# A change to a kernel

A Trainium2 kernel in raw Bass for eight cores. Each change is traced through the code before it is run; then its result is given, and at the end why.

## The kernel

This version passes the check below. Parts that the changes do not touch are left out, as marked.

~~~python
import contextlib
import numpy as np
import concourse.bass as bass
import concourse.mybir as mybir
from concourse.bass_utils import run_bass_kernel_spmd
F32 = mybir.dt.float32
BF16 = mybir.dt.bfloat16
I32 = mybir.dt.int32
AF = mybir.ActivationFunctionType
ALU = mybir.AluOpType
AX = mybir.AxisListType
T, D, FH, HH = 4096, 1024, 4096, 3072
DC = D // 128
FC = FH // 128
HC = HH // 128
S127 = 1.0 / 127.0
EPS = 1e-5
PARAMS = ("ln1w", "ln1b", "ln2w", "ln2b", "tdec", "tfir", "tmk", "tmv", "tmr", "ftmk", "ftmr")
class Arena:
    def __init__(self, sb, cols):
        self.sb, self.cols, self.top = sb, cols, 0
    def f32(self, *shape):
        n = int(np.prod(shape))
        a = (self.top + 7) & ~7
        self.top = a + n
        assert self.top <= self.cols, self.top
        ap = self.sb[:, a:a + n]
        return ap.rearrange("p (a b) -> p a b", a=shape[0]) if len(shape) > 1 else ap
    def bf16(self, *shape):
        n = (int(np.prod(shape)) + 1) // 2
        a = (self.top + 7) & ~7
        self.top = a + n
        assert self.top <= self.cols, self.top
        ap = self.sb[:, a:a + n].bitcast(BF16)
        return ap.rearrange("p (a b) -> p a b", a=shape[0]) if len(shape) > 1 else ap
def build():
    nc = bass.Bass("TRN2", target_bir_lowering=False)
    stack = contextlib.ExitStack()
    def dram(name, shape, dtype, kind="Internal"):
        return nc.dram_tensor(name, shape, dtype, kind=kind).ap()
    IN = "ExternalInput"
# ... lines 42 to 48 left out
    fwv_h = dram("fwv", [FH, D], F32, IN)
    wg_h = dram("wg", [HH, D], I32, IN)
    wu_h = dram("wu", [HH, D], I32, IN)
    wd_h = dram("wd", [D, HH], I32, IN)
    pv_h = {p: dram(p, [D], F32, IN) for p in PARAMS}
    out_h = dram("out", [T, D], F32, "ExternalOutput")
# ... lines 55 to 58 left out
    s_tm = dram("s_tm", [T, D], F32)
    fk2_fm = dram("fk2_fm", [FH, T], BF16)
    sfr_tm = dram("sfr_tm", [T, D], BF16)
    y1_tm = dram("y1_tm", [T, D], F32)
    y1_fm = dram("y1_fm", [D, T], BF16)
    wg_bf = dram("wg_bf", [HH, D], BF16)
    wu_bf = dram("wu_bf", [HH, D], BF16)
    wd_bf = dram("wd_bf", [D, HH], BF16)
    h_fm = dram("h_fm", [HH, T], BF16)
    COLS = 52224
    sb = stack.enter_context(nc.sbuf_tensor("arena", [128, COLS], F32))
    ps = stack.enter_context(nc.psum_tensor("psum", [128, 8, 512], F32))
    bank = [ps[:, b, :] for b in range(8)]
    def sem(name):
        return stack.enter_context(nc.semaphore(name))
    def sems(name, n):
        return [sem(f"{name}{j}") for j in range(n)]
    ar = Arena(sb, COLS)
    ident = ar.f32(128)
    P = {p: ar.f32(DC) for p in PARAMS}
    dw = ar.f32(DC)
    eu = ar.f32(DC)
    mhalf = ar.f32(8)
    epsb = ar.f32(1)
    stat2 = [ar.f32(32) for _ in range(2)]
    base = ar.top
# ... lines 85 to 88 left out
    dq_in = sem("dq_in")
    dq_out = sem("dq_out")
    def stage_end(e, k):
        e.drain().then_inc(bar, 1)
        e.wait_ge(bar, 5 * k)
    def ln_act(e, st, xa, dump, n, own, own0, red, redv, pl, pl0):
        for q in range(n):
            ins = e.activation(dump[:, q, :], xa[:, q, :], AF.Square, accum_out=st[:, 4 + q:5 + q])
        ins.then_inc(own, 1)
        e.wait_ge(red, redv)
        e.activation(st[:, 8:8 + n], st[:, 0:n], AF.Identity, scale=1.0 / D).then_inc(own, 1)
        e.wait_ge(own, own0 + 2)
        e.activation(st[:, 12:12 + n], st[:, 8:8 + n], AF.Square).then_inc(own, 1)
        e.activation(st[:, 28:28 + n], st[:, 4:4 + n], AF.Identity, scale=1.0 / D,
                     bias=epsb).then_inc(own, 1)
        e.wait_ge(pl, pl0 + 1)
        e.activation(st[:, 12:12 + n], st[:, 8:8 + n], AF.Identity, scale=-1.0).then_inc(own, 1)
    def ln_pool(e, st, n, own, own0, act, act0):
        e.wait_ge(act, act0 + 4)
        e.tensor_tensor(st[:, 16:16 + n], st[:, 28:28 + n], st[:, 12:12 + n],
                        ALU.subtract).then_inc(own, 1)
        e.wait_ge(own, own0 + 1)
        e.tensor_scalar(st[:, 16:16 + n], st[:, 16:16 + n], 1e-6, None, ALU.max).then_inc(own, 1)
        e.wait_ge(own, own0 + 2)
        e.tensor_tensor(st[:, 20:20 + n], st[:, 16:16 + n], mhalf[:, 0:n], ALU.pow).then_inc(own, 1)
        e.wait_ge(own, own0 + 3)
        e.wait_ge(act, act0 + 5)
        e.tensor_tensor(st[:, 24:24 + n], st[:, 12:12 + n], st[:, 20:20 + n],
                        ALU.mult).then_inc(own, 1)
    def ln_apply(e, st, xa, na, n, pl, plv):
        e.wait_ge(pl, plv)
        for q in range(n):
            ins = e.activation(na[:, q, :], xa[:, q, :], AF.Identity, bias=st[:, 24 + q:25 + q],
                               scale=st[:, 20 + q:21 + q])
        return ins
    def ini_gpsimd(e):
# ... lines 125 to 130 left out
        e.memset(stat2[0], 0.0).then_inc(ini_pool, 1)
        e.memset(stat2[1], 0.0).then_inc(ini_pool, 1)
        for p in PARAMS:
            e.dma_start(P[p], pv_h[p].rearrange("(c p) -> p c", p=128),
                        allow_slow_non_contiguous=True).then_inc(ini_par, 16)
        e.wait_ge(ini_pool, 6)
    def ini_scalar(e):
        e.wait_ge(ini_par, 16 * len(PARAMS))
        e.wait_ge(ini_pool, 6)
        e.activation(dw, P["tdec"], AF.Exp).then_inc(ini_act, 1)
        e.wait_ge(ini_act, 1)
        e.activation(dw, dw, AF.Exp, scale=-1.0).then_inc(ini_act, 1)
        e.activation(eu, P["tfir"], AF.Exp).then_inc(ini_act, 1)
    wstg = ar.bf16(3072)
# ... lines 145 to 159 left out
    NA = T // 512
    def a_sync(e):
        for i in range(NA):
            if i >= 2:
                e.wait_ge(A_ap, i - 1)
            e.dma_start(x_t2[i % 2], x_h[512 * i:512 * i + 512, :].rearrange(
                "(q p) d -> p q d", p=128)).then_inc(A_x[i % 2], 16)
    def a_gpsimd(e):
# ... lines 168 to 170 left out
        jobs = [(wg_h, wg_bf, c) for c in range(HC)] + [(wu_h, wu_bf, c) for c in range(HC)]
        jobs += [(wd_h, wd_bf, c) for c in range(DC)]
        n = len(jobs) // NA
        for i in range(NA):
# ... lines 175 to 177 left out
            for j in range(n * i, n * i + n):
                src, dst, c = jobs[j]
                w = src.shape[1]
                if j >= 1:
                    e.wait_ge(dq_out, 16 * j)
                e.dma_start(wstg[:, 0:w], src[c * 128:c * 128 + 128, :]).then_inc(dq_in, 16)
                e.wait_ge(dq_in, 16 * j + 16)
                e.dma_start(dst[c * 128:c * 128 + 128, :], wstg[:, 0:w]).then_inc(dq_out, 16)
        e.wait_ge(dq_out, 16 * len(jobs))
        stage_end(e, 1)
    def a_vector(e):
        for i in range(NA):
            st, x_t = stat2[i % 2], x_t2[i % 2]
            if i == 0:
                e.wait_ge(ini_pool, 6)
                e.wait_ge(A_zero, 1)
                e.wait_ge(ini_par, 16 * len(PARAMS))
            e.wait_ge(A_x[i % 2], 16 * (i // 2) + 16)
            if i >= 2:
                e.wait_ge(A_ap, i - 1)
            for q in range(4):
                ins = e.reduce_sum(st[:, q:q + 1], x_t[:, q, :], AX.X)
            ins.then_inc(A_red, 1)
            for dc in range(DC):
                e.wait_ge(A_ev, 8 * i + dc + 1)
                if 8 * i + dc >= 1:
                    e.wait_ge(A_mx, 8 * i + dc)
                if i >= 1:
                    e.wait_ge(A_cy, i)
                e.scalar_tensor_tensor(dnc, xn[:, dc, 1:513], 1.0, xn[:, dc, 0:512], ALU.mult,
                                       ALU.subtract).then_inc(A_dn, 1)
                e.wait_ge(A_dn, 8 * i + dc + 1)
                if i >= 2:
                    e.wait_ge(A_mm, 6 * (i - 1))
                for p in "kvr":
                    ins = e.scalar_tensor_tensor(
                        m2[p][i % 2][:, dc, :], dnc, P["tm" + p][:, dc:dc + 1],
                        xn[:, dc, 0:512], ALU.mult, ALU.add)
                ins.then_inc(A_mx, 1)
            if i >= 1:
                a_evac(e, i - 1)
        a_evac(e, NA - 1)
        stage_end(e, 1)
# ... lines 221 to 299 left out
    ar.top = base
# ... lines 301 to 308 left out
    def b_sync(e):
        stage_end(e, 1)
        for j in range(DC):
            if j >= 2:
                e.wait_ge(B_y, j - 1)
            for p, b in (("k", kb2), ("v", vb2), ("r", rb2)):
                e.dma_start(b[j % 2], fm[p][j * 128:j * 128 + 128, :]).then_inc(B_in[p][j % 2], 16)
        stage_end(e, 2)
    def b_gpsimd(e):
        e.memset(Abuf[:, 0:1], 0.0).then_inc(B_zero, 1)
        e.memset(Bbuf[:, 0:1], 0.0).then_inc(B_zero, 1)
        stage_end(e, 2)
# ... lines 321 to 378 left out
    def b_tensor(e):
        stage_end(e, 2)
    ar.top = base
# ... lines 382 to 389 left out
    fkst = ar.bf16(FC, 256)
    relu_t = ar.f32(1024)
# ... lines 392 to 397 left out
    C_zero, C_mk, C_re, C_sq, C_fo = sem("C_zero"), sem("C_mk"), sem("C_re"), sem("C_sq"), sem("C_fo")
    C_mr, C_sg, C_ro = sem("C_mr"), sem("C_sg"), sem("C_ro")
    NC = T // 256
# ... lines 401 to 527 left out
    def c_scalar(e):
        for i in range(NC):
# ... lines 530 to 541 left out
            for dc in range(DC):
# ... lines 543 to 547 left out
                e.activation(xn2[:, dc, 1:257], bank[dc][:, 0:256], AF.Identity,
                             bias=P["ln2b"][:, dc:dc + 1],
                             scale=P["ln2w"][:, dc:dc + 1]).then_inc(C_ev, 1)
        c_square(e, NC - 1)
        e.wait_ge(C_fo, 16 * NC)
        e.wait_ge(C_ro, 16 * NC)
        e.wait_ge(C_so, 16 * NC)
        stage_end(e, 3)
    def c_square(e, i):
        t0 = 256 * i
        if i >= 1:
            e.wait_ge(C_fo, 16 * i)
        for g in range(8):
            e.wait_ge(C_re, 8 * i + g + 1)
            e.activation(fkst[:, 4 * g:4 * g + 4, :].rearrange("p a b -> p (a b)"), relu_t,
                         AF.Square).then_inc(C_sq, 1)
        e.wait_ge(C_sq, 8 * i + 8)
        e.dma_start(fk2_fm.rearrange("(c p) t -> p c t", p=128)[:, :, t0:t0 + 256],
                    fkst).then_inc(C_fo, 16)
        if i >= 1:
            e.wait_ge(C_ro, 16 * i)
        for q in range(2):
            for oh in range(2):
                e.wait_ge(C_mr, 4 * i + 2 * q + oh + 1)
                e.activation(sfrst[:, q, oh * 512:oh * 512 + 512], bank[2 * q + oh],
                             AF.Sigmoid).then_inc(C_sg, 1)
# ... lines 574 to 576 left out
    ar.top = base
    fwv_sb = ar.bf16(FC, 1024)
    fk2c2 = [ar.bf16(FC, 512) for _ in range(2)]
    sfrc = ar.bf16(4, 1024)
    scc, y1p, y1t = ar.f32(4, 1024), ar.f32(4, 1024), ar.f32(4, 1024)
    y1f = ar.bf16(DC, 512)
    D_w, D_f, D_r, D_s = sem("D_w"), sems("D_f", 2), sem("D_r"), sem("D_s")
    D_mm, D_v, D_red, D_act, D_pl, D_ap = (sem("D_" + n) for n in ("mm", "v", "red", "act", "pl", "ap"))
    D_to, D_tp, D_ev, D_fo = sem("D_to"), sem("D_tp"), sem("D_ev"), sem("D_fo")
    ND = T // 512
    def d_sync(e):
        for i in range(ND):
            t0 = 512 * i
            if i >= 2:
                e.wait_ge(D_mm, 4 * (i - 1))
            e.dma_start(fk2c2[i % 2], fk2_fm.rearrange("(c p) t -> p c t", p=128)[:, :, t0:t0 + 512]
                        ).then_inc(D_f[i % 2], 16)
            if i >= 1:
                e.wait_ge(D_v, 16 * i)
            e.dma_start(sfrc, sfr_tm[t0:t0 + 512, :].rearrange("(q p) d -> p q d", p=128)
                        ).then_inc(D_r, 16)
            e.dma_start(scc, s_tm[t0:t0 + 512, :].rearrange("(q p) d -> p q d", p=128)
                        ).then_inc(D_s, 16)
        stage_end(e, 4)
    def d_gpsimd(e):
        e.dma_start(fwv_sb, fwv_h.rearrange("(c p) o -> p c o", p=128)).then_inc(D_w, 16)
        for i in range(ND):
            ln_pool(e, stat2[i % 2], 4, D_pl, 4 * i, D_act, 5 * i)
        stage_end(e, 4)
    def d_tensor(e):
        for i in range(ND):
            if i == 0:
                e.wait_ge(D_w, 16)
            e.wait_ge(D_f[i % 2], 16 * (i // 2) + 16)
            for q in range(4):
                if i >= 1:
                    e.wait_ge(D_ev, 8 * (i - 1) + 2 * q + 2)
                for oh in range(2):
                    for fc in range(FC):
                        ins = e.matmul(bank[2 * q + oh], fk2c2[i % 2][:, fc, q * 128:q * 128 + 128],
                                       fwv_sb[:, fc, oh * 512:oh * 512 + 512], start=(fc == 0),
                                       stop=(fc == FC - 1))
                ins.then_inc(D_mm, 1)
            e.wait_ge(D_ap, i + 1)
            for dc in range(DC):
                for q in range(4):
                    ins = e.transpose(bank[dc][:, q * 128:q * 128 + 128],
                                      y1t[:, q, dc * 128:dc * 128 + 128], ident)
                ins.then_inc(D_tp, 1)
        stage_end(e, 4)
    def d_vector(e):
        for i in range(ND):
            st = stat2[i % 2]
            e.wait_ge(D_r, 16 * i + 16)
            e.wait_ge(D_s, 16 * i + 16)
            if i >= 1:
                e.wait_ge(D_ap, i)
            for q in range(4):
                e.wait_ge(D_mm, 4 * i + q + 1)
                for oh in range(2):
                    o = slice(oh * 512, oh * 512 + 512)
                    e.scalar_tensor_tensor(y1p[:, q, o], bank[2 * q + oh], 1.0, sfrc[:, q, o],
                                           ALU.mult, ALU.mult).then_inc(D_v, 1)
                    e.wait_ge(D_v, 16 * i + 4 * q + 2 * oh + 1)
                    e.scalar_tensor_tensor(y1p[:, q, o], y1p[:, q, o], 1.0, scc[:, q, o],
                                           ALU.mult, ALU.add).then_inc(D_v, 1)
            e.wait_ge(D_v, 16 * i + 16)
            for q in range(4):
                ins = e.reduce_sum(st[:, q:q + 1], y1p[:, q, :], AX.X)
            ins.then_inc(D_red, 1)
        stage_end(e, 4)
    def d_scalar(e):
        for i in range(ND):
            t0, st = 512 * i, stat2[i % 2]
            e.wait_ge(D_v, 16 * i + 16)
            if i >= 1:
                e.wait_ge(D_tp, 8 * i)
                e.wait_ge(D_to, 16 * i)
                e.wait_ge(D_ap, i)
            ln_act(e, st, y1p, y1t, 4, D_act, 5 * i, D_red, i + 1, D_pl, 4 * i)
            ln_apply(e, st, y1p, y1t, 4, D_pl, 4 * i + 4).then_inc(D_ap, 1)
            e.wait_ge(D_ap, i + 1)
            e.dma_start(y1_tm[t0:t0 + 512, :].rearrange("(q p) d -> p q d", p=128),
                        y1t).then_inc(D_to, 16)
            if i >= 1:
                e.wait_ge(D_fo, 16 * i)
            for dc in range(DC):
                e.wait_ge(D_tp, 8 * i + dc + 1)
                e.activation(y1f[:, dc, :], bank[dc], AF.Copy).then_inc(D_ev, 1)
            e.wait_ge(D_ev, 8 * i + 8)
            e.dma_start(y1_fm.rearrange("(c p) t -> p c t", p=128)[:, :, t0:t0 + 512],
                        y1f).then_inc(D_fo, 16)
        e.wait_ge(D_to, 16 * ND)
        e.wait_ge(D_fo, 16 * ND)
        stage_end(e, 4)
    ar.top = base
    wgT, wuT = ar.bf16(DC, 3072), ar.bf16(DC, 3072)
    y1fc2 = [ar.bf16(DC, 512) for _ in range(2)]
    sgb = ar.bf16(HC, 512)
    hb2 = [ar.bf16(HC, 512) for _ in range(2)]
    E_w, E_y, E_mm, E_sg, E_h, E_o = sem("E_w"), sems("E_y", 2), sem("E_mm"), sem("E_sg"), sem("E_h"), sems("E_o", 2)
    def e_sync(e):
        for i in range(ND):
            if i >= 2:
                e.wait_ge(E_mm, 24 * (i - 1))
            e.dma_start(y1fc2[i % 2], y1_fm.rearrange("(c p) t -> p c t", p=128)[
                :, :, 512 * i:512 * i + 512]).then_inc(E_y[i % 2], 16)
        stage_end(e, 5)
    def e_gpsimd(e):
        stage_end(e, 5)
    def e_tensor(e):
        for i in range(ND):
            if i == 0:
                e.wait_ge(E_w, 16 * 16)
            e.wait_ge(E_y[i % 2], 16 * (i // 2) + 16)
            for g in range(12):
                n = 12 * i + g
                if n >= 2:
                    e.wait_ge(E_h, n - 1)
                for w in range(2):
                    for j in range(2):
                        hc = 2 * g + j
                        for kc in range(DC):
                            ins = e.matmul(bank[4 * (n % 2) + 2 * w + j],
                                           (wgT, wuT)[w][:, kc, hc * 128:hc * 128 + 128],
                                           y1fc2[i % 2][:, kc, :], start=(kc == 0),
                                           stop=(kc == DC - 1))
                    ins.then_inc(E_mm, 1)
        stage_end(e, 5)
    def e_scalar(e):
        for w_bf, w_t in ((wg_bf, wgT), (wu_bf, wuT)):
            for c in range(DC):
                e.dma_start_transpose(w_t[:, c, :], w_bf[:, c * 128:c * 128 + 128]).then_inc(E_w, 16)
        for i in range(ND):
            if i >= 1:
                e.wait_ge(E_h, 12 * i)
            for g in range(12):
                n = 12 * i + g
                e.wait_ge(E_mm, 2 * n + 1)
                for j in range(2):
                    ins = e.activation(sgb[:, 2 * g + j, :], bank[4 * (n % 2) + j], AF.Silu,
                                       scale=S127)
                ins.then_inc(E_sg, 1)
            e.wait_ge(E_h, 12 * i + 12)
            e.dma_start(h_fm.rearrange("(c p) t -> p c t", p=128)[:, :, 512 * i:512 * i + 512],
                        hb2[i % 2]).then_inc(E_o[i % 2], 16)
        e.wait_ge(E_o[0], 16 * ND // 2)
        e.wait_ge(E_o[1], 16 * ND // 2)
        stage_end(e, 5)
    def e_vector(e):
        for i in range(ND):
            if i >= 2:
                e.wait_ge(E_o[i % 2], 16 * (i // 2))
            for g in range(12):
                n = 12 * i + g
                e.wait_ge(E_mm, 2 * n + 2)
                e.wait_ge(E_sg, n + 1)
                for j in range(2):
                    ins = e.scalar_tensor_tensor(
                        hb2[i % 2][:, 2 * g + j, :], bank[4 * (n % 2) + 2 + j], 1.0,
                        sgb[:, 2 * g + j, :], ALU.mult, ALU.mult)
                ins.then_inc(E_h, 1)
        stage_end(e, 5)
    ar.top = base
    wdT = ar.bf16(HC, 1024)
    hc2 = [ar.bf16(HC, 512) for _ in range(2)]
    y1tc, y2p = ar.f32(4, 1024), ar.f32(4, 1024)
    F_w, F_h, F_y = sem("F_w"), sems("F_h", 2), sem("F_y")
    F_mm, F_v, F_red, F_act, F_pl, F_ap, F_o = (
        sem("F_" + n) for n in ("mm", "v", "red", "act", "pl", "ap", "o"))
    def f_sync(e):
        for i in range(ND):
            t0 = 512 * i
            if i >= 2:
                e.wait_ge(F_mm, 2 * (i - 1))
            e.dma_start(hc2[i % 2], h_fm.rearrange("(c p) t -> p c t", p=128)[:, :, t0:t0 + 512]
                        ).then_inc(F_h[i % 2], 16)
            if i >= 1:
                e.wait_ge(F_o, 16 * i)
            e.dma_start(y1tc, y1_tm[t0:t0 + 512, :].rearrange("(q p) d -> p q d", p=128)
                        ).then_inc(F_y, 16)
            e.wait_ge(F_ap, i + 1)
            e.dma_start(out_h[t0:t0 + 512, :].rearrange("(q p) d -> p q d", p=128),
                        y1tc).then_inc(F_o, 16)
        e.wait_ge(F_o, 16 * ND)
    def f_gpsimd(e):
        for i in range(ND):
            ln_pool(e, stat2[i % 2], 4, F_pl, 4 * i, F_act, 5 * i)
    def f_tensor(e):
        for i in range(ND):
            if i == 0:
                e.wait_ge(F_w, 16 * HC)
            e.wait_ge(F_h[i % 2], 16 * (i // 2) + 16)
            for b in range(2):
                if i >= 1:
                    e.wait_ge(F_v, 8 * (i - 1) + 4 * b + 4)
                for q in (2 * b, 2 * b + 1):
                    for oh in range(2):
                        for hc in range(HC):
                            ins = e.matmul(bank[2 * q + oh],
                                           hc2[i % 2][:, hc, q * 128:q * 128 + 128],
                                           wdT[:, hc, oh * 512:oh * 512 + 512], start=(hc == 0),
                                           stop=(hc == HC - 1))
                ins.then_inc(F_mm, 1)
    def f_vector(e):
        for i in range(ND):
            st = stat2[i % 2]
            e.wait_ge(F_y, 16 * i + 16)
            if i >= 1:
                e.wait_ge(F_ap, i)
            for q in range(4):
                e.wait_ge(F_mm, 2 * i + q // 2 + 1)
                for oh in range(2):
                    o = slice(oh * 512, oh * 512 + 512)
                    e.scalar_tensor_tensor(y2p[:, q, o], bank[2 * q + oh], S127 * S127,
                                           y1tc[:, q, o], ALU.mult, ALU.add).then_inc(F_v, 1)
            e.wait_ge(F_v, 8 * i + 8)
            for q in range(4):
                ins = e.reduce_sum(st[:, q:q + 1], y2p[:, q, :], AX.X)
            ins.then_inc(F_red, 1)
    def f_scalar(e):
        for c in range(HC):
            e.dma_start_transpose(wdT[:, c, :], wd_bf[:, c * 128:c * 128 + 128]).then_inc(F_w, 16)
        for i in range(ND):
            st = stat2[i % 2]
            e.wait_ge(F_v, 8 * i + 8)
            if i >= 1:
                e.wait_ge(F_o, 16 * i)
                e.wait_ge(F_ap, i)
            ln_act(e, st, y2p, y1tc, 4, F_act, 5 * i, F_red, i + 1, F_pl, 4 * i)
            ln_apply(e, st, y2p, y1tc, 4, F_pl, 4 * i + 4).then_inc(F_ap, 1)
    with nc.Block() as blk:
        @blk.sync
        def _(e):
            a_sync(e)
            b_sync(e)
            c_sync(e)
            d_sync(e)
            e_sync(e)
            f_sync(e)
        @blk.gpsimd
        def _(e):
            ini_gpsimd(e)
            a_gpsimd(e)
            b_gpsimd(e)
            c_gpsimd(e)
            d_gpsimd(e)
            e_gpsimd(e)
            f_gpsimd(e)
        @blk.tensor
        def _(e):
            a_tensor(e)
            b_tensor(e)
            c_tensor(e)
            d_tensor(e)
            e_tensor(e)
            f_tensor(e)
        @blk.vector
        def _(e):
            a_vector(e)
            b_vector(e)
            c_vector(e)
            d_vector(e)
            e_vector(e)
            f_vector(e)
        @blk.scalar
        def _(e):
            ini_scalar(e)
            a_scalar(e)
            b_scalar(e)
            c_scalar(e)
            d_scalar(e)
            e_scalar(e)
            f_scalar(e)
    stack.close()
    return nc
_IN_MAP = {
# ... lines 854 to 862 left out
def kernel(**inputs):
    nc = build()
    shared = {}
    for k, src in _IN_MAP.items():
# ... lines 867 to 869 left out
        shared[k] = a
# ... lines 871 to 879 left out
~~~

## The check

Each version is built for the chip and then run in the instruction-level simulator with its race detector on. The run must end, and the outputs must be finite and agree with the reference within bounds. A version can fail by a data race, a semaphore race, a deadlock, NaN or inf, wrong values, a read of memory that it has not written, or a refusal by the build. The simulator fills memory that was never written with NaN and refuses most reads of bytes that still belong to an earlier tile. The race detector takes semaphore waits and drains, with what follows from them, as order. Queue order serves between TensorE's matmuls and transposes, except in the row-tile case below; on another engine it does not order a compute instruction's write after an earlier compute instruction's read, whatever the distance. It also counts as data races, when nothing orders them, two engines on one PSUM bank and 32-partition quadrant, reads included; two matmuls from different row tiles of one tiling mode into one bank and quadrant; and two Pool instructions in which different Q7 cores both read or both write the same 16 partitions, the cores being counted from each operand's start partition. A wait on an engine's compute instruction covers its earlier compute instructions. Most reads of SBUF or PSUM bytes last written under another tensor's name are refused, padding included.

## Change 1, to the kernel above

~~~diff
--- before.py
+++ after.py
@@ -47,9 +47,9 @@
     fwk_h = dram("fwk", [D, FH], F32, IN)
     fwr_h = dram("fwr", [D, D], F32, IN)
     fwv_h = dram("fwv", [FH, D], F32, IN)
-    wg_h = dram("wg", [HH, D], I32, IN)
-    wu_h = dram("wu", [HH, D], I32, IN)
-    wd_h = dram("wd", [D, HH], I32, IN)
+    wg_h = dram("wg", [D, HH], I32, IN)
+    wu_h = dram("wu", [D, HH], I32, IN)
+    wd_h = dram("wd", [HH, D], I32, IN)
     pv_h = {p: dram(p, [D], F32, IN) for p in PARAMS}
     out_h = dram("out", [T, D], F32, "ExternalOutput")
     k_fm = dram("k_fm", [D, T], F32)
@@ -57,14 +57,10 @@
     r_fm = dram("r_fm", [D, T], F32)
     y_fm = dram("y_fm", [D, T], BF16)
     s_tm = dram("s_tm", [T, D], F32)
-    fk2_fm = dram("fk2_fm", [FH, T], BF16)
+    fk2_d = dram("fk2_d", [T // 256, 128, 2, FC, 128], BF16)
     sfr_tm = dram("sfr_tm", [T, D], BF16)
     y1_tm = dram("y1_tm", [T, D], F32)
-    y1_fm = dram("y1_fm", [D, T], BF16)
-    wg_bf = dram("wg_bf", [HH, D], BF16)
-    wu_bf = dram("wu_bf", [HH, D], BF16)
-    wd_bf = dram("wd_bf", [D, HH], BF16)
-    h_fm = dram("h_fm", [HH, T], BF16)
+    y1_fm = dram("y1_fm", [T // 128, 128, DC, 128], BF16)
     COLS = 52224
     sb = stack.enter_context(nc.sbuf_tensor("arena", [128, COLS], F32))
     ps = stack.enter_context(nc.psum_tensor("psum", [128, 8, 512], F32))
@@ -81,13 +77,12 @@
     mhalf = ar.f32(8)
     epsb = ar.f32(1)
     stat2 = [ar.f32(32) for _ in range(2)]
+    ar_bst = ar.f32(64)
     base = ar.top
     ini_pool = sem("ini_pool")
     ini_par = sem("ini_par")
     ini_act = sem("ini_act")
     bar = sem("bar")
-    dq_in = sem("dq_in")
-    dq_out = sem("dq_out")
     def stage_end(e, k):
         e.drain().then_inc(bar, 1)
         e.wait_ge(bar, 5 * k)
@@ -141,7 +136,6 @@
         e.wait_ge(ini_act, 1)
         e.activation(dw, dw, AF.Exp, scale=-1.0).then_inc(ini_act, 1)
         e.activation(eu, P["tfir"], AF.Exp).then_inc(ini_act, 1)
-    wstg = ar.bf16(3072)
     wk_sb, wv_sb, wr_sb = (ar.bf16(DC, 1024) for _ in range(3))
     x_t2 = [ar.f32(4, 1024) for _ in range(2)]
     n_t = ar.f32(4, 1024)
@@ -168,22 +162,10 @@
         for p, h in (("k", wk_h), ("v", wv_h), ("r", wr_h)):
             e.dma_start(w_sb[p], h.rearrange("(c p) o -> p c o", p=128)).then_inc(A_w[p], 16)
         e.memset(xn[:, :, 0:1], 0.0).then_inc(A_zero, 1)
-        jobs = [(wg_h, wg_bf, c) for c in range(HC)] + [(wu_h, wu_bf, c) for c in range(HC)]
-        jobs += [(wd_h, wd_bf, c) for c in range(DC)]
-        n = len(jobs) // NA
         for i in range(NA):
             ln_pool(e, stat2[i % 2], 4, A_pl, 4 * i, A_act, 5 * i)
             e.wait_ge(A_mx, 8 * i + 8)
             e.tensor_copy(xn[:, :, 0:1], xn[:, :, 512:513]).then_inc(A_cy, 1)
-            for j in range(n * i, n * i + n):
-                src, dst, c = jobs[j]
-                w = src.shape[1]
-                if j >= 1:
-                    e.wait_ge(dq_out, 16 * j)
-                e.dma_start(wstg[:, 0:w], src[c * 128:c * 128 + 128, :]).then_inc(dq_in, 16)
-                e.wait_ge(dq_in, 16 * j + 16)
-                e.dma_start(dst[c * 128:c * 128 + 128, :], wstg[:, 0:w]).then_inc(dq_out, 16)
-        e.wait_ge(dq_out, 16 * len(jobs))
         stage_end(e, 1)
     def a_vector(e):
         for i in range(NA):
@@ -387,7 +369,7 @@
     dn2 = ar.f32(256)
     m2k2 = [ar.bf16(DC, 256) for _ in range(2)]
     m2r2 = [ar.bf16(DC, 256) for _ in range(2)]
-    fkst = ar.bf16(FC, 256)
+    fkst = ar.bf16(2, FC * 128).rearrange("p q (c t) -> p q c t", c=FC)
     relu_t = ar.f32(1024)
     sfrst = ar.bf16(2, 1024)
     C_x, C_y = sems("C_x", 2), sems("C_y", 2)
@@ -559,11 +541,11 @@
             e.wait_ge(C_fo, 16 * i)
         for g in range(8):
             e.wait_ge(C_re, 8 * i + g + 1)
-            e.activation(fkst[:, 4 * g:4 * g + 4, :].rearrange("p a b -> p (a b)"), relu_t,
+            e.activation(fkst[:, :, 4 * g:4 * g + 4, :].rearrange("p q c t -> p c q t"),
+                         relu_t.rearrange("p (c q t) -> p c q t", c=4, q=2),
                          AF.Square).then_inc(C_sq, 1)
         e.wait_ge(C_sq, 8 * i + 8)
-        e.dma_start(fk2_fm.rearrange("(c p) t -> p c t", p=128)[:, :, t0:t0 + 256],
-                    fkst).then_inc(C_fo, 16)
+        e.dma_start(fk2_d[i], fkst).then_inc(C_fo, 16)
         if i >= 1:
             e.wait_ge(C_ro, 16 * i)
         for q in range(2):
@@ -574,280 +556,319 @@
         e.wait_ge(C_sg, 4 * i + 4)
         e.dma_start(sfr_tm[t0:t0 + 256, :].rearrange("(q p) d -> p q d", p=128),
                     sfrst).then_inc(C_ro, 16)
-    ar.top = base
-    fwv_sb = ar.bf16(FC, 1024)
-    fk2c2 = [ar.bf16(FC, 512) for _ in range(2)]
-    sfrc = ar.bf16(4, 1024)
-    scc, y1p, y1t = ar.f32(4, 1024), ar.f32(4, 1024), ar.f32(4, 1024)
-    y1f = ar.bf16(DC, 512)
-    D_w, D_f, D_r, D_s = sem("D_w"), sems("D_f", 2), sem("D_r"), sem("D_s")
-    D_mm, D_v, D_red, D_act, D_pl, D_ap = (sem("D_" + n) for n in ("mm", "v", "red", "act", "pl", "ap"))
-    D_to, D_tp, D_ev, D_fo = sem("D_to"), sem("D_tp"), sem("D_ev"), sem("D_fo")
-    ND = T // 512
-    def d_sync(e):
-        for i in range(ND):
-            t0 = 512 * i
-            if i >= 2:
-                e.wait_ge(D_mm, 4 * (i - 1))
-            e.dma_start(fk2c2[i % 2], fk2_fm.rearrange("(c p) t -> p c t", p=128)[:, :, t0:t0 + 512]
-                        ).then_inc(D_f[i % 2], 16)
-            if i >= 1:
-                e.wait_ge(D_v, 16 * i)
-            e.dma_start(sfrc, sfr_tm[t0:t0 + 512, :].rearrange("(q p) d -> p q d", p=128)
-                        ).then_inc(D_r, 16)
-            e.dma_start(scc, s_tm[t0:t0 + 512, :].rearrange("(q p) d -> p q d", p=128)
-                        ).then_inc(D_s, 16)
-        stage_end(e, 4)
-    def d_gpsimd(e):
-        e.dma_start(fwv_sb, fwv_h.rearrange("(c p) o -> p c o", p=128)).then_inc(D_w, 16)
-        for i in range(ND):
-            ln_pool(e, stat2[i % 2], 4, D_pl, 4 * i, D_act, 5 * i)
-        stage_end(e, 4)
-    def d_tensor(e):
-        for i in range(ND):
-            if i == 0:
-                e.wait_ge(D_w, 16)
-            e.wait_ge(D_f[i % 2], 16 * (i // 2) + 16)
-            for q in range(4):
-                if i >= 1:
-                    e.wait_ge(D_ev, 8 * (i - 1) + 2 * q + 2)
+    def cols(c0, n):
+        return sb[:, c0:c0 + n]
+    def f32v(c0, *shape):
+        n = int(np.prod(shape))
+        ap = cols(c0, n)
+        return ap.rearrange("p (a b) -> p a b", a=shape[0]) if len(shape) > 1 else ap
+    def bf16v(c0, *shape):
+        n = int(np.prod(shape)) // 2
+        ap = cols(c0, n).bitcast(BF16)
+        if len(shape) == 2:
+            return ap.rearrange("p (a b) -> p a b", a=shape[0])
+        if len(shape) == 3:
+            return ap.rearrange("p (a b c) -> p a b c", a=shape[0], b=shape[1])
+        return ap
+    R0 = (base + 15) & ~15
+    FV0 = R0
+    WG0, WU0 = FV0 + 16384, FV0 + 16384 + 12288
+    X0 = WU0 + 12288
+    assert X0 + 10240 <= COLS
+    fwv_sb = bf16v(FV0, FC, 1024)
+    wg_sb, wu_sb = bf16v(WG0, DC, 3072), bf16v(WU0, DC, 3072)
+    fkq = [bf16v(X0 + 2048 * j, FC, 128) for j in range(2)]
+    sq = [f32v(X0 + 4096 + 1024 * j, 1024) for j in range(2)]
+    sfq = [bf16v(X0 + 6144 + 512 * j, 1024) for j in range(2)]
+    y1q = [f32v(X0 + 7168 + 1024 * j, 1024) for j in range(2)]
+    y1s = [bf16v(X0 + 9216 + 512 * j, DC, 128) for j in range(2)]
+    bst = [ar_bst[:, 16 * j:16 * j + 12] for j in range(2)]
+    agg = [ar_bst[:, 32 + 8 * j:34 + 8 * j] for j in range(2)]
+    rstd = [ar_bst[:, 48 + 8 * j:49 + 8 * j] for j in range(2)]
+    NP = 8
+    P_w = sems("P_w", NP)
+    P_f, P_s, P_r = sems("P_f", 2), sems("P_s", 2), sems("P_r", 2)
+    P_mm, P_v, P_pl, P_ap, P_tp, P_ev = (sem("P_" + n) for n in ("mm", "v", "pl", "ap", "tp", "ev"))
+    P_to, P_fo = sems("P_to", 2), sems("P_fo", 2)
+    G_w = {w: sem("G_w" + w) for w in "gud"}
+    NQ = T // 128
+    def p_sync(e):
+        for q in range(NQ):
+            s, r = q % 2, slice(128 * q, 128 * q + 128)
+            if q >= 2:
+                e.wait_ge(P_mm, 2 * (q - 1))
+            e.dma_start(fkq[s], fk2_d[q // 2, :, q % 2, :, :]).then_inc(P_f[s], 16)
+            if q >= 2:
+                e.wait_ge(P_v, 5 * (q - 1))
+            e.dma_start(sfq[s], sfr_tm[r, :]).then_inc(P_r[s], 16)
+            e.dma_start(sq[s], s_tm[r, :]).then_inc(P_s[s], 16)
+    def p_gpsimd(e):
+        for c in range(NP):
+            n = FC // NP
+            e.dma_start(fwv_sb[:, n * c:n * c + n, :],
+                        fwv_h.rearrange("(c p) o -> p c o", p=128)[:, n * c:n * c + n, :]
+                        ).then_inc(P_w[c], 16)
+        e.dma_start(wg_sb, wg_h.rearrange("(c p) o -> p c o", p=128)).then_inc(G_w["g"], 16)
+        e.dma_start(wu_sb, wu_h.rearrange("(c p) o -> p c o", p=128)).then_inc(G_w["u"], 16)
+        for q in range(NQ):
+            s = q % 2
+            e.wait_ge(P_v, 5 * q + 5)
+            if q >= 2:
+                e.wait_ge(P_ap, q - 1)
+            e.tensor_scalar(rstd[s], agg[s][:, 1:2], EPS, -0.5, ALU.add, ALU.pow).then_inc(P_pl, 1)
+    def p_tensor(e):
+        n = FC // NP
+        for c in range(NP):
+            e.wait_ge(P_w[c], 16)
+            for q in range(2):
+                if c == 0:
+                    e.wait_ge(P_f[q], 16)
                 for oh in range(2):
-                    for fc in range(FC):
-                        ins = e.matmul(bank[2 * q + oh], fk2c2[i % 2][:, fc, q * 128:q * 128 + 128],
+                    for fc in range(n * c, n * c + n):
+                        ins = e.matmul(bank[2 * q + oh], fkq[q][:, fc, :],
                                        fwv_sb[:, fc, oh * 512:oh * 512 + 512], start=(fc == 0),
                                        stop=(fc == FC - 1))
-                ins.then_inc(D_mm, 1)
-            e.wait_ge(D_ap, i + 1)
-            for dc in range(DC):
-                for q in range(4):
-                    ins = e.transpose(bank[dc][:, q * 128:q * 128 + 128],
-                                      y1t[:, q, dc * 128:dc * 128 + 128], ident)
-                ins.then_inc(D_tp, 1)
-        stage_end(e, 4)
-    def d_vector(e):
-        for i in range(ND):
-            st = stat2[i % 2]
-            e.wait_ge(D_r, 16 * i + 16)
-            e.wait_ge(D_s, 16 * i + 16)
-            if i >= 1:
-                e.wait_ge(D_ap, i)
-            for q in range(4):
-                e.wait_ge(D_mm, 4 * i + q + 1)
-                for oh in range(2):
-                    o = slice(oh * 512, oh * 512 + 512)
-                    e.scalar_tensor_tensor(y1p[:, q, o], bank[2 * q + oh], 1.0, sfrc[:, q, o],
-                                           ALU.mult, ALU.mult).then_inc(D_v, 1)
-                    e.wait_ge(D_v, 16 * i + 4 * q + 2 * oh + 1)
-                    e.scalar_tensor_tensor(y1p[:, q, o], y1p[:, q, o], 1.0, scc[:, q, o],
-                                           ALU.mult, ALU.add).then_inc(D_v, 1)
-            e.wait_ge(D_v, 16 * i + 16)
-            for q in range(4):
-                ins = e.reduce_sum(st[:, q:q + 1], y1p[:, q, :], AX.X)
-            ins.then_inc(D_red, 1)
-        stage_end(e, 4)
-    def d_scalar(e):
-        for i in range(ND):
-            t0, st = 512 * i, stat2[i % 2]
-            e.wait_ge(D_v, 16 * i + 16)
-            if i >= 1:
-                e.wait_ge(D_tp, 8 * i)
-                e.wait_ge(D_to, 16 * i)
-                e.wait_ge(D_ap, i)
-            ln_act(e, st, y1p, y1t, 4, D_act, 5 * i, D_red, i + 1, D_pl, 4 * i)
-            ln_apply(e, st, y1p, y1t, 4, D_pl, 4 * i + 4).then_inc(D_ap, 1)
-            e.wait_ge(D_ap, i + 1)
-            e.dma_start(y1_tm[t0:t0 + 512, :].rearrange("(q p) d -> p q d", p=128),
-                        y1t).then_inc(D_to, 16)
-            if i >= 1:
-                e.wait_ge(D_fo, 16 * i)
-            for dc in range(DC):
-                e.wait_ge(D_tp, 8 * i + dc + 1)
-                e.activation(y1f[:, dc, :], bank[dc], AF.Copy).then_inc(D_ev, 1)
-            e.wait_ge(D_ev, 8 * i + 8)
-            e.dma_start(y1_fm.rearrange("(c p) t -> p c t", p=128)[:, :, t0:t0 + 512],
-                        y1f).then_inc(D_fo, 16)
-        e.wait_ge(D_to, 16 * ND)
-        e.wait_ge(D_fo, 16 * ND)
-        stage_end(e, 4)
-    ar.top = base
-    wgT, wuT = ar.bf16(DC, 3072), ar.bf16(DC, 3072)
-    y1fc2 = [ar.bf16(DC, 512) for _ in range(2)]
-    sgb = ar.bf16(HC, 512)
-    hb2 = [ar.bf16(HC, 512) for _ in range(2)]
-    E_w, E_y, E_mm, E_sg, E_h, E_o = sem("E_w"), sems("E_y", 2), sem("E_mm"), sem("E_sg"), sem("E_h"), sems("E_o", 2)
-    def e_sync(e):
-        for i in range(ND):
-            if i >= 2:
-                e.wait_ge(E_mm, 24 * (i - 1))
-            e.dma_start(y1fc2[i % 2], y1_fm.rearrange("(c p) t -> p c t", p=128)[
-                :, :, 512 * i:512 * i + 512]).then_inc(E_y[i % 2], 16)
-        stage_end(e, 5)
-    def e_gpsimd(e):
-        stage_end(e, 5)
-    def e_tensor(e):
-        for i in range(ND):
-            if i == 0:
-                e.wait_ge(E_w, 16 * 16)
-            e.wait_ge(E_y[i % 2], 16 * (i // 2) + 16)
-            for g in range(12):
-                n = 12 * i + g
-                if n >= 2:
-                    e.wait_ge(E_h, n - 1)
-                for w in range(2):
-                    for j in range(2):
-                        hc = 2 * g + j
-                        for kc in range(DC):
-                            ins = e.matmul(bank[4 * (n % 2) + 2 * w + j],
-                                           (wgT, wuT)[w][:, kc, hc * 128:hc * 128 + 128],
-                                           y1fc2[i % 2][:, kc, :], start=(kc == 0),
-                                           stop=(kc == DC - 1))
-                    ins.then_inc(E_mm, 1)
-        stage_end(e, 5)
-    def e_scalar(e):
-        for w_bf, w_t in ((wg_bf, wgT), (wu_bf, wuT)):
-            for c in range(DC):
-                e.dma_start_transpose(w_t[:, c, :], w_bf[:, c * 128:c * 128 + 128]).then_inc(E_w, 16)
-        for i in range(ND):
-            if i >= 1:
-                e.wait_ge(E_h, 12 * i)
-            for g in range(12):
-                n = 12 * i + g
-                e.wait_ge(E_mm, 2 * n + 1)
-                for j in range(2):
-                    ins = e.activation(sgb[:, 2 * g + j, :], bank[4 * (n % 2) + j], AF.Silu,
-                                       scale=S127)
-                ins.then_inc(E_sg, 1)
-            e.wait_ge(E_h, 12 * i + 12)
-            e.dma_start(h_fm.rearrange("(c p) t -> p c t", p=128)[:, :, 512 * i:512 * i + 512],
-                        hb2[i % 2]).then_inc(E_o[i % 2], 16)
-        e.wait_ge(E_o[0], 16 * ND // 2)
-        e.wait_ge(E_o[1], 16 * ND // 2)
-        stage_end(e, 5)
-    def e_vector(e):
-        for i in range(ND):
-            if i >= 2:
-                e.wait_ge(E_o[i % 2], 16 * (i // 2))
-            for g in range(12):
-                n = 12 * i + g
-                e.wait_ge(E_mm, 2 * n + 2)
-                e.wait_ge(E_sg, n + 1)
-                for j in range(2):
-                    ins = e.scalar_tensor_tensor(
-                        hb2[i % 2][:, 2 * g + j, :], bank[4 * (n % 2) + 2 + j], 1.0,
-                        sgb[:, 2 * g + j, :], ALU.mult, ALU.mult)
-                ins.then_inc(E_h, 1)
-        stage_end(e, 5)
-    ar.top = base
-    wdT = ar.bf16(HC, 1024)
-    hc2 = [ar.bf16(HC, 512) for _ in range(2)]
-    y1tc, y2p = ar.f32(4, 1024), ar.f32(4, 1024)
-    F_w, F_h, F_y = sem("F_w"), sems("F_h", 2), sem("F_y")
-    F_mm, F_v, F_red, F_act, F_pl, F_ap, F_o = (
-        sem("F_" + n) for n in ("mm", "v", "red", "act", "pl", "ap", "o"))
-    def f_sync(e):
-        for i in range(ND):
-            t0 = 512 * i
-            if i >= 2:
-                e.wait_ge(F_mm, 2 * (i - 1))
-            e.dma_start(hc2[i % 2], h_fm.rearrange("(c p) t -> p c t", p=128)[:, :, t0:t0 + 512]
-                        ).then_inc(F_h[i % 2], 16)
-            if i >= 1:
-                e.wait_ge(F_o, 16 * i)
-            e.dma_start(y1tc, y1_tm[t0:t0 + 512, :].rearrange("(q p) d -> p q d", p=128)
-                        ).then_inc(F_y, 16)
-            e.wait_ge(F_ap, i + 1)
-            e.dma_start(out_h[t0:t0 + 512, :].rearrange("(q p) d -> p q d", p=128),
-                        y1tc).then_inc(F_o, 16)
-        e.wait_ge(F_o, 16 * ND)
-    def f_gpsimd(e):
-        for i in range(ND):
-            ln_pool(e, stat2[i % 2], 4, F_pl, 4 * i, F_act, 5 * i)
-    def f_tensor(e):
-        for i in range(ND):
-            if i == 0:
-                e.wait_ge(F_w, 16 * HC)
-            e.wait_ge(F_h[i % 2], 16 * (i // 2) + 16)
-            for b in range(2):
-                if i >= 1:
-                    e.wait_ge(F_v, 8 * (i - 1) + 4 * b + 4)
-                for q in (2 * b, 2 * b + 1):
+                    if c == NP - 1:
+                        ins.then_inc(P_mm, 1)
+        p_transpose(e, 0)
+        for q in range(2, NQ):
+            s = q % 2
+            e.wait_ge(P_f[s], 16 * (q // 2) + 16)
+            for oh in range(2):
+                e.wait_ge(P_v, 5 * (q - 2) + oh + 1)
+                for fc in range(FC):
+                    ins = e.matmul(bank[2 * s + oh], fkq[s][:, fc, :],
+                                   fwv_sb[:, fc, oh * 512:oh * 512 + 512], start=(fc == 0),
+                                   stop=(fc == FC - 1))
+                ins.then_inc(P_mm, 1)
+            p_transpose(e, q - 1)
+        p_transpose(e, NQ - 1)
+    def p_transpose(e, q):
+        s = q % 2
+        e.wait_ge(P_ap, q + 1)
+        for h in range(2):
+            if q >= 2:
+                e.wait_ge(P_ev, 2 * (q - 2) + h + 1)
+            for j in range(4):
+                dc = 4 * h + j
+                ins = e.transpose(bank[4 + 2 * s + h][:, j * 128:j * 128 + 128],
+                                  y1q[s][:, dc * 128:dc * 128 + 128], ident)
+            ins.then_inc(P_tp, 1)
+    def p_vector(e):
+        for q in range(NQ):
+            s = q % 2
+            e.wait_ge(P_r[s], 16 * (q // 2) + 16)
+            e.wait_ge(P_s[s], 16 * (q // 2) + 16)
+            if q >= 2:
+                e.wait_ge(P_to[s], 16 * (q // 2))
+                e.wait_ge(P_tp, 2 * (q - 1))
+            for oh in range(2):
+                o = slice(oh * 512, oh * 512 + 512)
+                e.wait_ge(P_mm, 2 * q + oh + 1)
+                e.scalar_tensor_tensor(y1q[s][:, o], bank[2 * s + oh], 1.0, sfq[s][:, o], ALU.mult,
+                                       ALU.mult).then_inc(P_v, 1)
+            e.wait_ge(P_v, 5 * q + 2)
+            e.scalar_tensor_tensor(y1q[s], y1q[s], 1.0, sq[s], ALU.mult, ALU.add).then_inc(P_v, 1)
+            ln_stats(e, y1q[s], s, P_v, 5 * q + 3)
+            e.wait_ge(P_pl, q + 1)
+            e.tensor_scalar(y1q[s], y1q[s], agg[s][:, 0:1], rstd[s], ALU.subtract,
+                            ALU.mult).then_inc(P_ap, 1)
+    def ln_stats(e, y, s, own, own0):
+        e.wait_ge(own, own0)
+        e.bn_stats(bst[s][:, 0:6], y[:, 0:512])
+        e.bn_stats(bst[s][:, 6:12], y[:, 512:1024]).then_inc(own, 1)
+        e.wait_ge(own, own0 + 1)
+        e.bn_aggr(agg[s], bst[s]).then_inc(own, 1)
+    def p_scalar(e):
+        for q in range(NQ):
+            s = q % 2
+            e.wait_ge(P_ap, q + 1)
+            e.dma_start(y1_tm[128 * q:128 * q + 128, :], y1q[s]).then_inc(P_to[s], 16)
+            if q >= 2:
+                e.wait_ge(P_fo[s], 16 * (q // 2))
+            for h in range(2):
+                e.wait_ge(P_tp, 2 * q + h + 1)
+                e.activation(y1s[s][:, 4 * h:4 * h + 4, :].rearrange("p a b -> p (a b)"),
+                             bank[4 + 2 * s + h], AF.Copy).then_inc(P_ev, 1)
+            e.wait_ge(P_ev, 2 * q + 2)
+            e.dma_start(y1_fm[q], y1s[s]).then_inc(P_fo[s], 16)
+    NG = T // 256
+    wd_sb = bf16v(FV0, HC, 1024)
+    hb = [bf16v(FV0 + 12288, HC, 256), bf16v(X0 + 2048, HC, 256)]
+    sg = [bf16v(FV0 + 15360 + 256 * j, 512) for j in range(3)]
+    yf = [bf16v(X0 + 1024 * j, 2, DC, 128) for j in range(2)]
+    yt = [[f32v(X0 + 5120 + 2048 * j + 1024 * q, 1024) for q in range(2)] for j in range(2)]
+    G_y, G_t, G_o = sems("G_y", 2), sems("G_t", 2), sems("G_o", 2)
+    G_gu, G_sg, G_h, G_dn, G_v, G_pl, G_ap = (
+        sem("G_" + n) for n in ("gu", "sg", "h", "dn", "v", "pl", "ap"))
+    def g_load_y(e, i):
+        if i >= 2:
+            e.wait_ge(G_gu, 24 * (i - 1))
+        for q in range(2):
+            e.dma_start(yf[i % 2][:, q, :, :], y1_fm[2 * i + q]).then_inc(G_y[i % 2], 16)
+    def g_load_t(e, i):
+        if i >= 2:
+            e.wait_ge(G_o[i % 2], 32 * (i // 2))
+        for q in range(2):
+            r = 256 * i + 128 * q
+            e.dma_start(yt[i % 2][q], y1_tm[r:r + 128, :]).then_inc(G_t[i % 2], 16)
+    def g_out(e, i):
+        for q in range(2):
+            r = 256 * i + 128 * q
+            e.wait_ge(G_ap, 2 * i + q + 1)
+            e.dma_start(out_h[r:r + 128, :], yt[i % 2][q]).then_inc(G_o[i % 2], 16)
+    def g_sync(e):
+        e.wait_ge(P_fo[0], 16 * 2)
+        e.wait_ge(P_fo[1], 16 * 2)
+        e.wait_ge(P_mm, 2 * (NQ - 1))
+        g_load_y(e, 0)
+        g_load_y(e, 1)
+        e.wait_ge(P_tp, 2 * NQ)
+        for s in range(2):
+            e.wait_ge(P_fo[s], 16 * (NQ // 2))
+            e.wait_ge(P_to[s], 16 * (NQ // 2))
+        g_load_t(e, 0)
+        g_load_t(e, 1)
+        for i in range(2, NG + 2):
+            if i < NG:
+                g_load_y(e, i)
+            g_out(e, i - 2)
+            if i < NG:
+                g_load_t(e, i)
+        for s in range(2):
+            e.wait_ge(G_o[s], 32 * (NG // 2))
+    def g_gpsimd(e):
+        e.wait_ge(P_mm, 2 * NQ)
+        e.dma_start(wd_sb, wd_h.rearrange("(c p) o -> p c o", p=128)).then_inc(G_w["d"], 16)
+        for q in range(2 * NG):
+            s = q % 2
+            e.wait_ge(G_v, 4 * q + 4)
+            if q >= 2:
+                e.wait_ge(G_ap, q - 1)
+            e.tensor_scalar(rstd[s], agg[s][:, 1:2], EPS, -0.5, ALU.add, ALU.pow).then_inc(G_pl, 1)
+    def g_tensor(e):
+        for i in range(NG + 1):
+            if i < NG:
+                if i == 0:
+                    e.wait_ge(G_w["g"], 16)
+                    e.wait_ge(G_w["u"], 16)
+                    e.wait_ge(P_v, 5 * NQ)
+                e.wait_ge(G_y[i % 2], 32 * (i // 2) + 32)
+                for g in range(12):
+                    n = 12 * i + g
+                    if n >= 2:
+                        e.wait_ge(G_h, n - 1)
+                    for w in range(2):
+                        for j in range(2):
+                            hc = 2 * g + j
+                            for kc in range(DC):
+                                ins = e.matmul(bank[2 * (n % 2) + w][:, 256 * j:256 * j + 256],
+                                               (wg_sb, wu_sb)[w][:, kc, hc * 128:hc * 128 + 128],
+                                               yf[i % 2][:, :, kc, :], start=(kc == 0),
+                                               stop=(kc == DC - 1))
+                        ins.then_inc(G_gu, 1)
+            if i >= 1:
+                if i == 1:
+                    e.wait_ge(G_w["d"], 16)
+                    e.wait_ge(P_ev, 2 * NQ)
+                e.wait_ge(G_h, 12 * i)
+                for q in range(2):
                     for oh in range(2):
+                        if i >= 2:
+                            e.wait_ge(G_v, 8 * (i - 2) + 4 * q + oh + 1)
                         for hc in range(HC):
-                            ins = e.matmul(bank[2 * q + oh],
-                                           hc2[i % 2][:, hc, q * 128:q * 128 + 128],
-                                           wdT[:, hc, oh * 512:oh * 512 + 512], start=(hc == 0),
+                            ins = e.matmul(bank[4 + 2 * q + oh],
+                                           hb[(i - 1) % 2][:, hc, q * 128:q * 128 + 128],
+                                           wd_sb[:, hc, oh * 512:oh * 512 + 512], start=(hc == 0),
                                            stop=(hc == HC - 1))
-                ins.then_inc(F_mm, 1)
-    def f_vector(e):
-        for i in range(ND):
-            st = stat2[i % 2]
-            e.wait_ge(F_y, 16 * i + 16)
-            if i >= 1:
-                e.wait_ge(F_ap, i)
-            for q in range(4):
-                e.wait_ge(F_mm, 2 * i + q // 2 + 1)
-                for oh in range(2):
-                    o = slice(oh * 512, oh * 512 + 512)
-                    e.scalar_tensor_tensor(y2p[:, q, o], bank[2 * q + oh], S127 * S127,
-                                           y1tc[:, q, o], ALU.mult, ALU.add).then_inc(F_v, 1)
-            e.wait_ge(F_v, 8 * i + 8)
-            for q in range(4):
-                ins = e.reduce_sum(st[:, q:q + 1], y2p[:, q, :], AX.X)
-            ins.then_inc(F_red, 1)
-    def f_scalar(e):
-        for c in range(HC):
-            e.dma_start_transpose(wdT[:, c, :], wd_bf[:, c * 128:c * 128 + 128]).then_inc(F_w, 16)
-        for i in range(ND):
-            st = stat2[i % 2]
-            e.wait_ge(F_v, 8 * i + 8)
-            if i >= 1:
-                e.wait_ge(F_o, 16 * i)
-                e.wait_ge(F_ap, i)
-            ln_act(e, st, y2p, y1tc, 4, F_act, 5 * i, F_red, i + 1, F_pl, 4 * i)
-            ln_apply(e, st, y2p, y1tc, 4, F_pl, 4 * i + 4).then_inc(F_ap, 1)
+                        ins.then_inc(G_dn, 1)
+    def g_scalar(e):
+        e.wait_ge(P_mm, 2 * NQ)
+        for n in range(12 * NG):
+            e.wait_ge(G_gu, 2 * n + 1)
+            if n >= 3:
+                e.wait_ge(G_h, n - 2)
+            e.activation(sg[n % 3], bank[2 * (n % 2)], AF.Silu, scale=S127).then_inc(G_sg, 1)
+    def g_h(e, n):
+        i, g = n // 12, n % 12
+        e.wait_ge(G_gu, 2 * n + 2)
+        e.wait_ge(G_sg, n + 1)
+        e.scalar_tensor_tensor(hb[i % 2][:, 2 * g:2 * g + 2, :].rearrange("p a b -> p (a b)"),
+                               bank[2 * (n % 2) + 1], 1.0, sg[n % 3], ALU.mult,
+                               ALU.mult).then_inc(G_h, 1)
+    def g_apply(e, k):
+        y = yt[(k // 2) % 2][k % 2]
+        e.wait_ge(G_pl, k + 1)
+        e.tensor_scalar(y, y, agg[k % 2][:, 0:1], rstd[k % 2], ALU.subtract,
+                        ALU.mult).then_inc(G_ap, 1)
+    def g_vector(e):
+        e.wait_ge(P_mm, 2 * NQ)
+        e.wait_ge(P_v, 5 * NQ)
+        e.wait_ge(P_ap, NQ)
+        for i in range(NG + 1):
+            if i < NG:
+                for g in range(12):
+                    if g == 0 and i >= 2:
+                        e.wait_ge(G_dn, 4 * (i - 1))
+                    g_h(e, 12 * i + g)
+                    if g == 0 and i >= 2:
+                        g_apply(e, 2 * (i - 2) + 1)
+            elif i >= 2:
+                g_apply(e, 2 * (i - 2) + 1)
+            if i >= 1:
+                c = i - 1
+                e.wait_ge(G_t[c % 2], 32 * (c // 2) + 32)
+                for q in range(2):
+                    k, y = 2 * c + q, yt[c % 2][q]
+                    if k >= 2:
+                        e.wait_ge(G_ap, k - 1)
+                    for oh in range(2):
+                        o = slice(oh * 512, oh * 512 + 512)
+                        e.wait_ge(G_dn, 2 * k + oh + 1)
+                        e.scalar_tensor_tensor(y[:, o], bank[4 + 2 * q + oh], S127 * S127, y[:, o],
+                                               ALU.mult, ALU.add).then_inc(G_v, 1)
+                    ln_stats(e, y, q, G_v, 4 * k + 2)
+                    if q == 0:
+                        g_apply(e, k)
+        g_apply(e, 2 * NG - 1)
     with nc.Block() as blk:
         @blk.sync
         def _(e):
             a_sync(e)
             b_sync(e)
             c_sync(e)
-            d_sync(e)
-            e_sync(e)
-            f_sync(e)
+            p_sync(e)
+            g_sync(e)
         @blk.gpsimd
         def _(e):
             ini_gpsimd(e)
             a_gpsimd(e)
             b_gpsimd(e)
             c_gpsimd(e)
-            d_gpsimd(e)
-            e_gpsimd(e)
-            f_gpsimd(e)
+            p_gpsimd(e)
+            g_gpsimd(e)
         @blk.tensor
         def _(e):
             a_tensor(e)
             b_tensor(e)
             c_tensor(e)
-            d_tensor(e)
-            e_tensor(e)
-            f_tensor(e)
+            p_tensor(e)
+            g_tensor(e)
         @blk.vector
         def _(e):
             a_vector(e)
             b_vector(e)
             c_vector(e)
-            d_vector(e)
-            e_vector(e)
-            f_vector(e)
+            p_vector(e)
+            g_vector(e)
         @blk.scalar
         def _(e):
             ini_scalar(e)
             a_scalar(e)
             b_scalar(e)
             c_scalar(e)
-            d_scalar(e)
-            e_scalar(e)
-            f_scalar(e)
+            p_scalar(e)
+            g_scalar(e)
     stack.close()
     return nc
 _IN_MAP = {
@@ -867,6 +888,8 @@
         a = np.ascontiguousarray(np.asarray(inputs[src]))
         if a.ndim == 3 and a.shape[0] == 1:
             a = a.reshape(-1)
+        if k in ("wg", "wu", "wd"):
+            a = np.ascontiguousarray(a.T)
         shared[k] = a
     x_full = np.ascontiguousarray(np.asarray(inputs["L0_attn_x"]))
     in_maps = []
~~~

### Trace

1. Hunks in order:
- Inputs: `wg`, `wu`, `wd` take transposed shapes; `kernel` transposes them on the host.
- DRAM: `fk2_fm` becomes `fk2_d` [16,128,2,32,128]; `y1_fm` becomes [32,128,8,128]; `wg_bf`, `wu_bf`, `wd_bf`, `h_fm` go.
- `ar_bst` (64 columns) joins the constants; `dq_in`, `dq_out`, `wstg` and the dequantise loop go.
- `fkst` becomes 4-D [p,q,c,t]; `c_square` writes it through a permuted view.
- D, E and F become P (32 passes of 128 tokens, banks 0-3 matmul, 4-7 transpose) and G (16 passes of 256 tokens, banks 0-3 gate/up, 4-7 down). New semaphores `P_*`, `G_*`; `stage_end` 4 and 5 go.

2. Space. The constants are ident 128, 11 params of 8, dw, eu, mhalf (240), epsb to 241, stat2 at 248 to 312, `ar_bst` to 376. R0 = 384. FV0 = 384, WG0 = 16768, WU0 = 29056, X0 = 41344, X0+10240 = 51584 columns, or 206336 bytes of 208896. Fits, and the assert holds. Stages B and C move up 64 columns; their totals are in left-out lines, and stage A loses 1536 columns of `wstg`.

3. Does `c_square` still put elements in place? `relu_t` is 4 chunks of 256 tokens, viewed as (c 4, q 2, t 128). The destination view has the same dims, with steps 128, 4096, 1: three free dims, legal for ScalarE. `fkst` is 8192 bf16 as before. `fk2_d[i]` is [128,2,32,128], equal to `fkst`. The `C_fo` waits are kept, and `e.wait_ge(C_fo, 16 * NC)` stands before `stage_end(e, 3)`, so `p_sync` reads `fk2_d` complete.

4. Removed dequantise loop: the only waits it held were on `dq_in` and `dq_out`. `e.wait_ge(A_mx, 8 * i + 8)` and the `A_cy` increment stay, and `stage_end(e, 1)` stays.

5. Weights. `wg_h` [1024,3072] as "(c p) o -> p c o" gives [128,8,3072], d on partitions, which the stationary slice needs; `wd_h` gives [128,24,1024]. int32 to bf16 is a casting DMA from GpSimd; the Trainium skill ties casts to SWDGE. Values within 127 are exact in bf16. The old transposes gave the same layout.

6. P first trips. Tensor: c=0 waits `P_w[0]`, `P_f[0]`, `P_f[1]`, and runs fc 0-3 in banks 0,1,2,3. Four open groups share no bank, so each `start` clears only its own bank, as the Trainium skill states of zero regions. At c=7 `P_mm` goes 1..4. Vector q=0 waits `P_mm` 1 and 2, then adds at `P_v` 2, stats at 3, aggregate at 4, ending at 5. Pool waits 5 and writes `rstd[0]`. The apply gives `P_ap` 1. `p_transpose(0)` waits that, then banks 4,5.

7. P middle, q=10, s=0. `fkq[0]` load waits `P_mm` 18, which is q=8 done. `sfq`/`sq` wait `P_v` 45, q=8 done. Tensor bank 0 waits `P_v` 41, the read of q=8's bank 0. Vector's write of `y1q[0]` waits `P_to[0]` 80 (q=0..8, five stores) and `P_tp` 18 (q=8). Transpose waits `P_ev` 17, 18. Scalar's `y1s[0]` waits `P_fo[0]` 80. All exact.

8. Are `bst`, `agg`, `rstd` safe over slot reuse? `bst[0]` rewritten at q=10 follows `bn_aggr` of q=8, which Pool waited for (`P_v` 45) and Vector then met through `P_pl` 9. `agg[0]` is read by Pool, covered by `P_pl`, and by the apply, covered by `P_to`, whose store waited `P_ap`. `rstd[0]` rewrite waits `P_ap` 9. Within `ln_stats`, the second `bn_stats` increments and covers the first. Closed.

9. Deadlock in P? Tensor order is mm 0/1, T0, mm 2, T1, mm 3. T1 needs `P_ap` 2, which needs mm 1 only. Vector q=2 needs T0 and the store of q=0, both earlier. No cycle.

10. P to G overlays. `yf` X0..2048 lies on `fkq[0]`, last read at q=30: `P_mm` 62 covers it. `y1_fm` blocks 0-3 are covered by `P_fo[0]` and `P_fo[1]` at 32. `yt` X0+5120..9216 lies on `sq[1]`, `sfq`, `y1q`: `P_tp` 64 plus the full `P_to` and `P_fo` waits cover them, reaching Vector's reads through `P_ap`. `hb[1]` X0+2048..5120 lies on `fkq[1]` and `sq[0]`: `g_vector` waits `P_mm` 64 and `P_v` 160. `wd_sb`, `hb[0]`, `sg` lie on `fwv_sb`: each writer waits `P_mm` 64. All are under "arena", so no name refusal.

11. PSUM in G. Gate/up waits `P_v` 160 before banks 0-3; for n≥2 it waits `G_h` n-1, and that instruction waited `G_sg` n-1, so both readers of n-2 are finished. Scalar reads bank 2(n%2) and Vector 2(n%2)+1: different banks. The j=1 `start` clears the bank's bits after j=0's group has closed; data stays. Down waits `P_ev` 64 for banks 4-7, then `G_v` 8(i-2)+4q+oh+1, the exact read of the previous use.

12. G counts at i=2. Vector waits `G_dn` 4 before writing `hb[0]`, which is down of 0 complete. `sg[n%3]` waits `G_h` n-2, use n-3. `yf[0]` reload waits `G_gu` 24. `yt[0]` reload waits `G_o[0]` 32, both stores. k=2 waits `G_ap` 1; k=3 waits `G_ap` 2, given by `g_apply(1)` after the first `g_h` of i=2, earlier on the queue. Final trip i=16: `elif` applies 29, k=30, 31 follow, then `g_apply(31)`.

13. Cycle in G? Sync at i issues `yf` i before waiting for stores of i-2, whose second apply needs gate/up n=12i, which needs `yf` i. The order suits. Vector's tail at i needs `yt` i-1, issued in sync trip i-1. Tensor's down i-1 needs `G_h` 12i, before Vector's tail. No cycle.

14. Semaphore races: paired DMAs on `G_y`, `G_t`, `G_o` are waited for at whole 32s, and the next pair starts only after a chain through that wait. Single-slot `P_*` semaphores likewise.

15. Operands. Moving operand `yf[i % 2][:, :, kc, :]` is [128,2,128] against a 256-column output; 256 elements each, within one bank. Whether the builder compares shapes by rank is not printed, and the Trainium skill does not say. `y1q` and `ident` are both fp32, with fp32 output. Pool's pow on [128,1] touches only SBUF; each Vector operation has at most one PSUM input.

16. Values. bn mean/variance with EPS and power -0.5 matches the old variance plus `epsb` by its use, apart from a 1e-6 clamp that is below EPS. Scale S127 in Silu and S127² at the end are unchanged.

17. Forecast: no fault found. The riskiest new access is `yt` over `y1q`, `sq[1]` and `sfq`, closed by `e.wait_ge(P_tp, 2 * NQ)` with the `P_to` waits. What remains is the builder's view of the 3-D moving operand and the left-out space totals. A pass is expected.

Verdict before the run: it passes the check (chance of passing: 83 in 100).

### Result

The version was refused by the build.

~~~text
AssertionError: tensor_scalar on nc.gpsimd: op0=add and op1=pow must each be one of bypass, add, subtract, mult, max, min, is_equal, is_gt, is_ge, is_le, is_lt, the Pool engine's TENSOR_SCALAR op set (neuron-cc: NCC_IXCG966 "Instruction engine check failed (Pool)"; a bit-vector op pair is a Vector-engine-only form there, NCC_IBIR766). not_equal and the bit-vector ops run on nc.vector.tensor_scalar; divide, pow, mod and abs_max on neither engine's tensor_scalar
  line 885, in kernel: nc = build()
  line 842, in build: @blk.gpsimd
  line 848, in _: p_gpsimd(e)
  line 618, in p_gpsimd: e.tensor_scalar(rstd[s], agg[s][:, 1:2], EPS, -0.5, ALU.add, ALU.pow).then_inc(P_pl, 1)
~~~

## Trying a fix

The message refuses `op1=pow` in a Pool `tensor_scalar`; `op0=add` is in the allowed set. Change 1 set this off in `p_gpsimd`, where one instruction adds `EPS` and raises to -0.5. `g_gpsimd` repeats it with `G_pl`; the build stopped at the first. The replaced code took its power with Pool `tensor_tensor` and `mhalf`, a form that built. A repair can split each line: add `EPS` into `rstd[s]`, wait for it, then raise it by `mhalf[:, 0:1]`, likely filled with -0.5 in left-out lines. Each pass then gives two increments, so the readers need `P_pl` at 2q+2 and `G_pl` at 2k+2. Moving the power to Vector is no cure, since the message excludes `pow` from `tensor_scalar` there too.

~~~diff
--- before.py
+++ after.py
@@ -616,5 +616,7 @@
             if q >= 2:
                 e.wait_ge(P_ap, q - 1)
-            e.tensor_scalar(rstd[s], agg[s][:, 1:2], EPS, -0.5, ALU.add, ALU.pow).then_inc(P_pl, 1)
+            e.tensor_scalar(rstd[s], agg[s][:, 1:2], EPS, None, ALU.add).then_inc(P_pl, 1)
+            e.wait_ge(P_pl, 2 * q + 1)
+            e.tensor_tensor(rstd[s], rstd[s], mhalf[:, 0:1], ALU.pow).then_inc(P_pl, 1)
     def p_tensor(e):
         n = FC // NP
@@ -671,5 +673,5 @@
             e.scalar_tensor_tensor(y1q[s], y1q[s], 1.0, sq[s], ALU.mult, ALU.add).then_inc(P_v, 1)
             ln_stats(e, y1q[s], s, P_v, 5 * q + 3)
-            e.wait_ge(P_pl, q + 1)
+            e.wait_ge(P_pl, 2 * q + 2)
             e.tensor_scalar(y1q[s], y1q[s], agg[s][:, 0:1], rstd[s], ALU.subtract,
                             ALU.mult).then_inc(P_ap, 1)
@@ -746,5 +748,7 @@
             if q >= 2:
                 e.wait_ge(G_ap, q - 1)
-            e.tensor_scalar(rstd[s], agg[s][:, 1:2], EPS, -0.5, ALU.add, ALU.pow).then_inc(G_pl, 1)
+            e.tensor_scalar(rstd[s], agg[s][:, 1:2], EPS, None, ALU.add).then_inc(G_pl, 1)
+            e.wait_ge(G_pl, 2 * q + 1)
+            e.tensor_tensor(rstd[s], rstd[s], mhalf[:, 0:1], ALU.pow).then_inc(G_pl, 1)
     def g_tensor(e):
         for i in range(NG + 1):
@@ -799,5 +803,5 @@
     def g_apply(e, k):
         y = yt[(k // 2) % 2][k % 2]
-        e.wait_ge(G_pl, k + 1)
+        e.wait_ge(G_pl, 2 * k + 2)
         e.tensor_scalar(y, y, agg[k % 2][:, 0:1], rstd[k % 2], ALU.subtract,
                         ALU.mult).then_inc(G_ap, 1)
~~~

Both Pool lines now use forms that the passing kernel already built. The wait between them orders the in-place power after the add, and each Vector reader waits for the second increment of its own pass. `P_ap` and `G_ap` still guard the reuse of `rstd`. No space is added. What weighs against a pass is what the refusal hid: the shapes that `bn_aggr` and the three-dimensional moving operand must have. Chance of passing: 80 in 100.

The patched version passed the check.

The pass confirms both split lines together with the readers' new counts; no run tested a hunk alone, and the patched version was not run on a chip. It cures the fault and gives up only the fused instruction. Of "forms that the passing kernel already built", the printed lines bear out the power; they show Pool's `tensor_scalar` only with `ALU.max`, not `ALU.add`. The fill of `mhalf` was a guess at left-out lines.

## Why change 1 failed

The deciding rule comes from the message: a `tensor_scalar` on `nc.gpsimd` is built only when both of its ops belong to that engine's listed set. Before the change `ln_pool` kept within it: it clamped with `ALU.max` alone and took the power in a separate `tensor_tensor`, with a wait on its own count between the two.

On a chip. The build refuses this version, so no program exists and nothing reaches a chip.

The trace in hindsight. Step 15 went wrong: "Pool's pow on [128,1] touches only SBUF" checked the memory and the shape and assumed that the op was allowed in that instruction. The printed `ln_pool` gave a strong hint, since it keeps `ALU.pow` out of its `tensor_scalar`. The change fused `add` and `pow` into a form printed nowhere in the passing kernel.

Step 16 treated the same instruction as a question of values only.

Step 17's "no fault found" was false: it named the SBUF overlay, the 3-D moving operand and the left-out space totals as the risks and left this instruction out. The patched version keeps all three unchanged and passes, so none was a fault for this check.

To carry over. When a change fuses two ALU ops into one `tensor_scalar`, check each op against the set that engine's instruction takes, apart from memory and shape; `pow` is not in `tensor_scalar`'s set on Pool or VectorE, while `tensor_tensor` with `pow` on Pool builds here.
